# A change to a kernel

A Trainium2 kernel in raw Bass. Each change is traced through the code before it is run; then its result is given, and at the end why.

## The inputs

The reference program's inputs, by name, type and shape:

~~~text
L0_attn_x: float32 [16, 256, 128]
L0_attn_Wq: float32 [128, 128]
L0_attn_bq: float32 [128]
L0_attn_Wk: float32 [128, 32]
L0_attn_bk: float32 [32]
L0_attn_Wv: float32 [128, 32]
L0_attn_bv: float32 [32]
L0_attn_Wo: float32 [128, 128]
L0_attn_bo: float32 [128]
L0_attn_g1: float32 [128]
L0_attn_b1: float32 [128]
L0_attn_Wf1: float32 [128, 512]
L0_attn_bf1: float32 [512]
L0_attn_Wf2: float32 [512, 128]
L0_attn_bf2: float32 [128]
L0_attn_g2: float32 [128]
L0_attn_b2: float32 [128]
L0_ffn_gate_w: float32 [8, 128]
L0_ffn_w1: float32 [8, 448, 128]
L0_ffn_w2: float32 [8, 128, 448]
L0_ffn_w3: float32 [8, 448, 128]
~~~

## The kernel

This version passes the check below. Parts that the changes do not touch are left out, as marked.

~~~python
from contextlib import ExitStack
import numpy as np
import concourse.bass as bass
from concourse import mybir
P = 128
B, T, D = 16, 256, 128
NTOK = B * T
NT = NTOK // P
TPB = T // P
NH, NKV, HD = 16, 4, 8
G = NH // NKV
WIN = 32
NBLK = T // WIN
KW = 2 * WIN
DFF = 512
FC = DFF // P
E, FE = 8, 448
# ... lines 18 to 24 stand in the diff
VW = NKV * HD + NKV
NEG = -1e30
def layer(nc, x, wqkv, bqkv, wo, bo, g1, b1, g2, b2, wf1, bf1, wf2, bf2, gate, w1, w3, w2,
          ident, cosf, sinf, maskadd, qmask, vmask, tri, rev, tilegrid, xs, ys, out):
    F32, BF16, I32 = mybir.dt.float32, mybir.dt.bfloat16, mybir.dt.int32
    ALU, ACT, AX = mybir.AluOpType, mybir.ActivationFunctionType, mybir.AxisListType
    ds = bass.ds
    ctx = ExitStack()
    with ctx:
# ... lines 34 to 39 left out
        x1_sb = sb("x1_sb", [P, NT, D])
        h2T_sb = sb("h2T_sb", [P, NTOK])
        w1_sb = sb("w1_sb", [P, E * ESTRIDE])
        w3_sb = sb("w3_sb", [P, E * ESTRIDE])
        w2_sb = sb("w2_sb", [FP, E * ESTRIDE])
        wqkv_sb = sb("wqkv_sb", [P, 192])
        bqkv_sb = sb("bqkv_sb", [P, 192])
        wo_sb = sb("wo_sb", [P, D])
        bo_sb = sb("bo_sb", [P, D])
        bf2_sb = sb("bf2_sb", [P, D])
        wf1_sb = sb("wf1_sb", [P, DFF])
        wf2_sb = sb("wf2_sb", [P, FC, D])
        cols_sb = sb("cols_sb", [P, 4 + FC])
        gate_sb = sb("gate_sb", [P, E])
        ident_sb = sb("ident_sb", [P, P])
        identb_sb = sb("identb_sb", [P, P], BF16)
        maskb_sb = sb("maskb_sb", [P, NBLK * KW], BF16)
# ... lines 57 to 99 left out
        mult = sb("mult", [P, NT, 2])
# ... lines 101 to 103 left out
        te = sb("te", [P, SLOT_TILES], I32)
        past = table(SLOT_TILES * 7)
        hbuf = sb("hbuf", [P, TPB, D])
        hT = sb("hT", [P, T])
        qkb = sb("qkb", [P, TPB, 160])
        vb = sb("vb", [P, TPB, G, 32])
        ra = sb("ra", [P, TPB, 160])
        rb = sb("rb", [P, TPB, 160])
        qr = sb("qr", [P, TPB, P])
        kr = sb("kr", [P, TPB, G, 32])
        kT = sb("kT", [P, 2, WIN + T])
        qbd = sb("qbd", [P, 2, NBLK, NKV, WIN])
        vt = sb("vt", [P, T])
        vbd = sb("vbd", [P, 2, NBLK + 1, VW])
        rmax = sb("rmax", [P, G, NBLK])
        S = sb("S", [P, G, NBLK * KW])
        pT = arena.rearrange("p (b n g q) -> p b n g q", b=2, n=2 * NBLK, g=G)
        rsum = sb("rsum", [P, NBLK, NKV])
        on = sb("on", [P, T])
        outT = sb("outT", [P, T])
# ... lines 124 to 127 left out
        h2 = sb("h2", [P, TPB, D])
        xstage = sb("xstage", [P, TPB, D])
        istage = sb("istage", [P, TPB, 2], I32)
        xsb = sb("xsb", [P, 2, D])
        xsT = sb("xsT", [P, 2, P])
        act1 = sb("act1", [P, 2, FE])
        inter = sb("inter", [P, 2, FE])
        iT = xnT[0:FP]
        ysb = sb("ysb", [P, 2, D])
        gT = arena.rearrange("p (b c n) -> p b c n", b=2, c=FC)
        gidx = sb("gidx", [P, 2, 8], I32)
# ... lines 139 to 144 stand in the diff
        xs_zeroed = sem("xs_zeroed")
        stats_a, aggr_a, rstd_a, var_a = sem("stats_a"), sem("aggr_a"), sem("rstd_a"), sem("var_a")
        xn_ready, stats_b, aggr_b, rstd_b, var_b = (sem("xn_ready"), sem("stats_b"), sem("aggr_b"),
                                                    sem("rstd_b"), sem("var_b"))
# ... lines 149 to 155 left out
        h_ready, hT_psum, hT_ready, qkv_psum, qkv_biased = (sem("h_ready"), sem("hT_psum"), sem("hT_ready"),
                                                            sem("qkv_psum"), sem("qkv_biased"))
        rope_parts, rope_ready, heads_psum, kT_ready, qbd_ready = (sem("rope_parts"), sem("rope_ready"),
                                                                   sem("heads_psum"), sem("kT_ready"), sem("qbd_ready"))
        vt_ready, vbd_ready, scores_psum, rowmax_ready, shifted = (sem("vt_ready"), sem("vbd_ready"),
                                                                   sem("scores_psum"), sem("rowmax_ready"), sem("shifted"))
        exp_ready, pT_ready, pv_psum, rsum_ready, pv_normed = (sem("exp_ready"), sem("pT_ready"), sem("pv_psum"),
                                                               sem("rsum_ready"), sem("pv_normed"))
        outT_ready, wo_psum, x1_ready, stats_2, aggr_2, var_2, rstd_2 = (
            sem("outT_ready"), sem("wo_psum"), sem("x1_ready"), sem("stats_2"), sem("aggr_2"), sem("var_2"), sem("rstd_2"))
        h2_ready, h2T_psum, h2T_ready = sem("h2_ready"), sem("h2T_psum"), sem("h2T_ready")
        staged, scattered = sem("staged"), [sem(f"scattered{i}") for i in range(TPB)]
        slots_in = [sem(f"slots_in{i}") for i in range(2)]
        xsT_psum, xsT_ready, h1_psum, h3_psum = sem("xsT_psum"), sem("xsT_ready"), sem("h1_psum"), sem("h3_psum")
        silu_ready, inter_ready, iT_psum, iT_ready = sem("silu_ready"), sem("inter_ready"), sem("iT_psum"), sem("iT_ready")
        y_psum, y_ready, y_stored = sem("y_psum"), sem("y_ready"), [sem(f"y_stored{i}") for i in range(2)]
# ... lines 172 to 175 left out
        g1c, b1c, g2c, b2c = (cols_sb[:, i:i + 1] for i in range(4))
# ... lines 177 to 189 left out
        def exists(b):
            return not isinstance(b, int) or 0 <= b < B
        def some(n):
            return not isinstance(n, int) or n > 0
        block = ctx.enter_context(nc.Block())
        @block.sync
        def _(sp):
            xv = x.rearrange("(t p) d -> p t d", p=P)
            for i in range(2):
                half = slice(i * NT // 2, (i + 1) * NT // 2)
                sp.dma_start(x_sb[:, half, :], xv[:, half, :]).then_inc(x_in[i], 16)
# ... lines 201 to 206 left out
            for dst, src in small:
                sp.dma_start(dst, src).then_inc(small_in, 16)
            sp.wait_ge(zeros_set, 1)
            xz = xs.rearrange("(p r) d -> p (r d)", p=P)
            for r0 in range(0, SLOT_TILES, 8):
                n = min(8, SLOT_TILES - r0) * D
                sp.dma_start(xz[:, r0 * D:r0 * D + n], zero_sb[:, 0:n]).then_inc(xs_zeroed, 16)
            for dst, src in ((w1_sb, w1), (w3_sb, w3), (w2_sb, w2)):
                sp.dma_start(dst, src).then_inc(weights_in, 16)
            for p in range(TPB):
                sp.wait_ge(scattered[p], 2 * 16 * B)
            def load_slots(j, p, first=False):
                if not first:
                    sp.wait_ge(xsT_psum, j - 1)
                sp.dma_start(xsb[:, p, :], xs[ds(j * P, P), :]).then_inc(slots_in[p], 16)
            def store_rows(j, p):
                sp.wait_ge(y_ready, j + 1)
# ... lines 224 to 236 stand in the diff
                for p in range(2):
                    sp.wait_ge(combined, 2 * i + p + 1)
                    sp.dma_start(ov[:, ds((2 * i + p) * 4, 4), :], osb[:, p]).then_inc(stored[p], 16)
            for p in range(2):
                sp.wait_ge(stored[p], 16 * GROUPS_A // 2)
        @block.gpsimd
        def _(pool):
# ... lines 244 to 256 left out
            def group_a2(g, p):
# ... lines 258 to 262 left out
                nc.gpsimd.tensor_copy(mu2_sb[:, ds(g * 4, 4)], mvB[:, p, :, 0]).then_inc(rstd_b, 1)
# ... lines 264 to 275 left out
            def rope(b):
                pool.wait_ge(qkv_biased, b + 1)
# ... lines 278 to 283 left out
                nc.gpsimd.tensor_tensor(r4[:, :, 1, :], q4[:, :, 0, :], s4[:, :, 1, :], ALU.mult).then_inc(rope_parts, 1)
# ... lines 285 to 298 left out
            def scatter(b):
                for t in range(TPB):
                    if some(b):
                        pool.wait_ge(scattered[t], 2 * 16 * b)
                    nc.gpsimd.tensor_copy(xstage[:, t, :], xn_sb[:, ds(b * TPB + t, 1), :].rearrange("p a d -> p (a d)"))
                    nc.gpsimd.tensor_copy(istage[:, t, :],
                                          slot[:, ds(b * TPB + t, 1), :].rearrange("p a d -> p (a d)")).then_inc(staged, 1)
                    wait_apart_pool("staged", staged, b * TPB + t + 1)
                    for c in range(2):
# ... lines 308 to 328 stand in the diff
            pool.wait_ge(x1_ready, B)
            flat = "p t d -> p (t d)"
            nc.gpsimd.tensor_tensor(x_sb.rearrange(flat), x_sb.rearrange(flat), x1_sb.rearrange(flat),
                                    ALU.add).then_inc(resid_part, 1)
            pool.wait_ge(resid_part, 1)
            nc.gpsimd.tensor_tensor(x_sb, x_sb, bc(bf2_sb.rearrange("p (a d) -> p a d", a=1), [P, NT, D]),
                                    ALU.add).then_inc(resid_ready, 1)
            for p in range(2):
                pool.wait_ge(y_stored[p], 16 * ((SLOT_TILES + 1 - p) // 2))
            def gather(i, p, first):
# ... lines 339 to 341 left out
                nc.gpsimd.tensor_copy(gidx[:, p, :], slot[:, ds(4 * i, 4), :].rearrange("p t c -> p (t c)")).then_inc(gidx_ready, 1)
# ... lines 343 to 353 left out
        def _(dve):
# ... lines 355 to 395 left out
            def keep_scores(g, p):
                dve.wait_ge(gate_psum, g + 1)
                nc.vector.tensor_copy(sc[:, ds(4 * g, 4), :].rearrange("p t e -> p (t e)"),
                                      bank[2 + p][:, 0:4 * E]).then_inc(gate_kept, 1)
# ... lines 400 to 473 left out
            nc.vector.tensor_scalar(te, tef, float(ESTRIDE), None, ALU.mult).then_inc(experts_ready, 1)
# ... lines 475 to 478 left out
            nc.vector.reciprocal(mult, mult).then_inc(mult_ready, 1)
            def h_of(b):
                if some(b):
                    dve.wait_ge(hT_psum, b)
                for t in range(TPB):
                    row = ds(b * TPB + t, 1)
                    last = nc.vector.tensor_scalar(
                        hbuf[:, t, :], xn_sb[:, row, :].rearrange("p a d -> p (a d)"),
                        mu2_sb[:, row], rs2_sb[:, row], ALU.subtract, ALU.mult)
                last.then_inc(h_ready, 1)
            def bias(b):
                dve.wait_ge(qkv_psum, b + 1)
# ... lines 491 to 497 stand in the diff
                    last = nc.vector.tensor_tensor(
                        vb[:, t], bc(src[:, t, 160:192].rearrange("p (a c) -> p a c", a=1), [P, G, 32]),
                        bc(bqkv_sb[:, 160:192].rearrange("p (a c) -> p a c", a=1), [P, G, 32]), ALU.add)
                last.then_inc(qkv_biased, 1)
            def values_T(b):
# ... lines 503 to 509 stand in the diff
                    dve.wait_ge(pv_psum, b - 1)
                nc.vector.tensor_tensor(
                    vbd[:, p, 1:NBLK + 1, 0:NKV * HD], vt.rearrange("p (n c) -> p n c", n=NBLK),
# ... lines 513 to 519 stand in the diff
                if some(b):
                    dve.wait_ge(pT_ready, G * b + g - (G - 1))
                nc.vector.tensor_tensor(S[:, g, :].rearrange("p (n k) -> p n k", k=KW), src,
                                        bc(rmax[:, g, :].rearrange("p (n a) -> p n a", a=1), [P, NBLK, KW]),
                                        ALU.subtract).then_inc(shifted, 1)
            def weights_T(b, p, g):
                dve.wait_ge(exp_ready, G * b + g + 1)
                if some(b - 1):
                    dve.wait_ge(pv_psum, b - 1)
# ... lines 529 to 535 stand in the diff
                    on.rearrange("p (n h d) -> p n h d", h=NKV, d=HD),
                    pv[:, :, 0:NKV * HD].rearrange("p n (h d) -> p n h d", d=HD),
                    bc(rsum.rearrange("p n (h a) -> p n h a", a=1), [P, NBLK, NKV, HD]), ALU.mult).then_inc(pv_normed, 1)
                dve.wait_ge(pv_normed, b + 1)
                nc.vector.transpose(outT, on).then_inc(outT_ready, 1)
# ... lines 541 to 547 stand in the diff
                    last = nc.vector.bn_stats(st2[:, t, :], x1_sb[:, ds(b * TPB + t, 1), :].rearrange("p a d -> p (a d)"))
                last.then_inc(stats_2, 1)
                if some(b):
                    dve.wait_ge(h2_ready, b)
                wait_apart_dve("stats_2", stats_2, b + 1)
                for t in range(TPB):
                    nc.vector.bn_aggr(mv2[:, t, :], st2[:, t, :]).then_inc(aggr_2, 1)
            def h2_of(b):
                dve.wait_ge(rstd_2, b + 1)
                if some(b):
                    dve.wait_ge(h2T_psum, b)
                for t in range(TPB):
                    last = nc.vector.tensor_scalar(
# ... lines 561 to 592 stand in the diff
            dve.wait_ge(consts_set, 2)
            h_of(0)
            h_of(1)
            bias(0)
# ... lines 597 to 636 stand in the diff
                for c in range(2):
                    for t in range(4):
                        last = nc.vector.scalar_tensor_tensor(
                            osb[:, p, t, :], grow[:, p, 2 * t + c, :],
                            mult[:, ds(4 * i + t, 1), :].rearrange("p a c -> p (a c)")[:, c:c + 1],
                            osb[:, p, t, :], ALU.mult, ALU.add)
# ... lines 643 to 653 left out
        def _(act):
            act.dma_start(maskb_sb, maskadd).then_inc(mask_in, 16)
            def keep_xn(g, p):
                act.wait_ge(xn_ready, g + 1)
                nc.scalar.activation(xn_sb[:, ds(4 * g, 4), :].rearrange("p t d -> p (t d)"),
                                     xnst[:, p].rearrange("p t d -> p (t d)"), ACT.Copy).then_inc(xn_kept, 1)
            def take_xnT(g, p, first):
# ... lines 661 to 663 left out
                nc.scalar.activation(xnT[:, p, :], bank[p], ACT.Copy).then_inc(xnT_ready, 1)
# ... lines 665 to 672 left out
            nc.scalar.activation(dist, dist, ACT.Exp, scale=-1.0).then_inc(route_exp, 1)
            act.wait_ge(small_in, 16 * N_SMALL)
            def take_hT(b):
# ... lines 676 to 768 stand in the diff
            with act.Fori(1, GROUPS_A // 2) as i:
                for p in range(2):
                    gelu(2 * i + p, p, False)
        @block.tensor
        def _(pe):
            def transpose_xn(g, p, first):
# ... lines 775 to 806 left out
            nc.tensor.matmul(bank[6][:, 256:512], ones_sb, flat, start=True, stop=True).then_inc(ranks_psum, 1)
            def transpose_h(b):
                pe.wait_ge(h_ready, b + 1)
# ... lines 810 to 978 stand in the diff
                if not first:
# ... lines 980 to 986 stand in the diff
            for p in range(2):
                up(p + 1, False)
                down(p, p, True)
            with pe.Fori(1, GROUPS_A // 2 - 1) as i:
# ... lines 991 to 997 left out
def constants():
    f32 = np.float32
    p = np.arange(P)
    half = HD // 2
# ... lines 1002 to 1020 left out
def laid_out(i):
    def rows(v):
        return np.broadcast_to(v, (P, v.shape[0]))
    heads = (NKV, G, HD)
# ... lines 1025 to 1064 left out
~~~

## The check

Each version is built for the chip and then run in the instruction-level simulator with its race detector on. The run must end, and the outputs must be finite and agree with the reference within bounds. A version can fail by a data race, a semaphore race, a deadlock, NaN or inf, wrong values, a read of memory that it has not written, or a refusal by the build. The simulator fills memory that was never written with NaN and refuses most reads of bytes that still belong to an earlier tile.

## Change 1, to the kernel above

~~~diff
--- before.py
+++ after.py
@@ -18,7 +18,10 @@
 EC = 4
 FP = FE // EC
 ESTRIDE = 512
-SLOT_TILES = (2 * NTOK + E * (P - 1)) // P
+LEAD = 4
+TILES = 6
+SLOT_TILES = TILES * (B - LEAD)
+assert SLOT_TILES >= (2 * NTOK + E * (P - 1)) // P
 EPS = 1e-5
 JITTER2 = 0.02
 GROUPS_A = NT // 4
@@ -139,6 +142,8 @@
         grow = S.rearrange("p g (a d) -> p (g a) d", d=D).rearrange("p (b n) d -> p b n d", b=2)
         osb = zero_sb.rearrange("p (b t d) -> p b t d", b=2, t=4)
         bank = [ctx.enter_context(nc.psum_tensor(f"bank{i}", [P, 512], F32))[:] for i in range(8)]
+        qkv_bank, turn_bank = bank[2], bank[3]
+        h1_bank, h3_bank, iT_bank, y_bank = bank[4:8]
         small_in, x_in, weights_in = sem("small_in"), [sem(f"x_in{i}") for i in range(2)], sem("weights_in")
         mask_in = sem("mask_in")
         zeros_set, pool_consts, consts_set = sem("zeros_set"), sem("pool_consts"), sem("consts_set")
@@ -224,13 +229,12 @@
                 sp.dma_start(ys[ds(j * P, P), :], ysb[:, p, :]).then_inc(y_stored[p], 16)
             load_slots(0, 0, first=True)
             load_slots(1, 1, first=True)
-            load_slots(2, 0)
-            with sp.Fori(0, (SLOT_TILES - 3) // 2) as i:
+            with sp.Fori(0, (SLOT_TILES - 2) // 2) as i:
+                load_slots(2 * i + 2, 0)
+                store_rows(2 * i, 0)
                 load_slots(2 * i + 3, 1)
-                store_rows(2 * i, 0)
-                load_slots(2 * i + 4, 0)
                 store_rows(2 * i + 1, 1)
-            for j in range(SLOT_TILES - 3, SLOT_TILES):
+            for j in range(SLOT_TILES - 2, SLOT_TILES):
                 store_rows(j, j % 2)
             ov = out.rearrange("(t p) d -> p t d", p=P)
             with sp.Fori(0, GROUPS_A // 2) as i:
@@ -308,21 +312,21 @@
                         nc.gpsimd.indirect_dma_start(
                             xs, bass.IndirectOffsetOnAxis(ap=istage[:, t, c:c + 1], axis=0), xstage[:, t, :], None
                         ).then_inc(scattered[t], 16)
-            def step(k):
+            def step(k, scatters=0):
                 if exists(k - 2):
                     rstd2_of(k - 2)
                 if exists(k + 2):
                     rope(k + 2)
-                if exists(k):
-                    scatter(k)
+                for b in range(scatters * k, scatters * (k + 1) if scatters else 0):
+                    scatter(b)
             pool.wait_ge(xn_kept, GROUPS_A)
             rope(0)
             rope(1)
             pool.wait_ge(slots_ready, 1)
             pool.wait_ge(xs_zeroed, 16 * ((SLOT_TILES + 7) // 8))
-            for k in range(3):
-                step(k)
-            with pool.Fori(3, B - 3) as k:
+            for k in range(LEAD):
+                step(k, scatters=B // LEAD)
+            with pool.Fori(LEAD, B - 3) as k:
                 step(k)
             for k in range(B - 3, B + 2):
                 step(k)
@@ -491,7 +495,7 @@
                 if some(b):
                     dve.wait_ge(rope_ready, b)
                     dve.wait_ge(heads_psum, b)
-                src = bank[4][:, 0:TPB * 192].rearrange("p (t c) -> p t c", t=TPB)
+                src = qkv_bank[:, 0:TPB * 192].rearrange("p (t c) -> p t c", t=TPB)
                 nc.vector.tensor_tensor(qkb, src[:, :, 0:160],
                                         bc(bqkv_sb[:, 0:160].rearrange("p (a c) -> p a c", a=1), [P, TPB, 160]), ALU.add)
                 for t in range(TPB):
@@ -503,7 +507,7 @@
                 dve.wait_ge(heads_psum, b + 1)
                 if some(b):
                     dve.wait_ge(vbd_ready, b)
-                nc.vector.transpose(vt, bank[6][:, 0:T]).then_inc(vt_ready, 1)
+                nc.vector.transpose(vt, qkv_bank[:, 0:T]).then_inc(vt_ready, 1)
             def values(b, p):
                 dve.wait_ge(vt_ready, b + 1)
                 if some(b - 1):
@@ -513,7 +517,7 @@
                     bc(vmask_sb[:, 0:NKV * HD].rearrange("p (a c) -> p a c", a=1), [P, NBLK, NKV * HD]),
                     ALU.mult).then_inc(vbd_ready, 1)
             def shift(b, g):
-                src = bank[g].rearrange("p (n k) -> p n k", k=KW)
+                src = bank[g % 2].rearrange("p (n k) -> p n k", k=KW)
                 dve.wait_ge(scores_psum, G * b + g + 1)
                 nc.vector.tensor_reduce(rmax[:, g, :], src, AX.X, ALU.max).then_inc(rowmax_ready, 1)
                 dve.wait_ge(rowmax_ready, G * b + g + 1)
@@ -529,7 +533,7 @@
                 nc.vector.transpose(pT[:, p, :, g, :], S[:, g, :].rearrange("p (n q) -> p n q", q=WIN)).then_inc(pT_ready, 1)
             def norm(b):
                 dve.wait_ge(pv_psum, b + 1)
-                pv = bank[7][:, 0:NBLK * VW].rearrange("p (n c) -> p n c", c=VW)
+                pv = turn_bank[:, 0:NBLK * VW].rearrange("p (n c) -> p n c", c=VW)
                 nc.vector.reciprocal(rsum, pv[:, :, NKV * HD:VW]).then_inc(rsum_ready, 1)
                 dve.wait_ge(rsum_ready, b + 1)
                 nc.vector.tensor_tensor(
@@ -541,7 +545,7 @@
             def residual(b):
                 dve.wait_ge(wo_psum, b + 1)
                 rows = ds(b * TPB, TPB)
-                nc.vector.tensor_tensor(x1_sb[:, rows, :], bank[6][:, T:2 * T].rearrange("p (t d) -> p t d", t=TPB),
+                nc.vector.tensor_tensor(x1_sb[:, rows, :], qkv_bank[:, T:2 * T].rearrange("p (t d) -> p t d", t=TPB),
                                         x1_sb[:, rows, :], ALU.add).then_inc(x1_ready, 1)
                 wait_apart_dve("x1_ready", x1_ready, b + 1)
                 for t in range(TPB):
@@ -561,32 +565,65 @@
                         h2[:, t, :], x1_sb[:, ds(b * TPB + t, 1), :].rearrange("p a d -> p (a d)"),
                         mv2[:, t, 0:1], rstd2[:, t:t + 1], ALU.subtract, ALU.mult)
                 last.then_inc(h2_ready, 1)
-            def step(k, p):
+            def gated(j, p):
+                dve.wait_ge(h3_psum, j + 1)
+                dve.wait_ge(silu_ready, j + 1)
+                if some(j - 1):
+                    dve.wait_ge(iT_psum, j - 1)
+                nc.vector.tensor_tensor(inter[:, p, :], h3_bank[:, 0:FE], act1[:, p, :], ALU.mult).then_inc(inter_ready, 1)
+            def inter_T(j, p):
+                dve.wait_ge(iT_psum, j + 1)
+                if some(j - 1):
+                    dve.wait_ge(y_psum, j - 1)
+                nc.vector.tensor_copy(iT[:, p, :], iT_bank[0:FP, :]).then_inc(iT_ready, 1)
+            def step(k, p, j=None):
+                def tile_gated(i):
+                    if j is not None:
+                        gated(j + i, i % 2)
+                def tile_T(i):
+                    if j is not None:
+                        inter_T(j + i, i % 2)
                 if exists(k - 2):
                     norm(k - 2)
-                if exists(k):
-                    values(k, p)
-                    shift(k, 0)
-                    shift(k, 1)
-                    weights_T(k, p, 0)
-                if exists(k - 2):
-                    residual(k - 2)
-                if exists(k):
-                    shift(k, 2)
-                    weights_T(k, p, 1)
-                if exists(k + 2):
-                    bias(k + 2)
-                if exists(k + 1):
-                    values_T(k + 1)
+                tile_gated(0)
+                if exists(k - 1):
+                    weights_T(k - 1, 1 - p, 0)
+                    weights_T(k - 1, 1 - p, 1)
+                tile_T(0)
                 if exists(k + 3):
                     h_of(k + 3)
                 if exists(k):
+                    shift(k, 0)
+                tile_gated(1)
+                if exists(k + 2):
+                    bias(k + 2)
+                if exists(k - 1):
+                    weights_T(k - 1, 1 - p, 2)
+                tile_T(1)
+                if exists(k):
+                    shift(k, 1)
+                tile_gated(2)
+                if exists(k - 2):
+                    residual(k - 2)
+                if exists(k - 1):
+                    weights_T(k - 1, 1 - p, 3)
+                tile_T(2)
+                if exists(k):
+                    shift(k, 2)
+                tile_gated(3)
+                if exists(k + 1):
+                    values_T(k + 1)
+                tile_T(3)
+                if exists(k):
                     shift(k, 3)
-                    weights_T(k, p, 2)
+                tile_gated(4)
                 if exists(k - 2):
                     h2_of(k - 2)
-                if exists(k):
-                    weights_T(k, p, 3)
+                tile_T(4)
+                tile_gated(5)
+                if exists(k + 1):
+                    values(k + 1, 1 - p)
+                tile_T(5)
             dve.wait_ge(xn_kept, GROUPS_A)
             dve.wait_ge(rstd_b, GROUPS_A)
             dve.wait_ge(xb_kept, GROUPS_A)
@@ -597,40 +634,22 @@
             h_of(2)
             bias(1)
             values_T(0)
-            for k in range(3):
+            values(0, 0)
+            for k in range(LEAD):
                 step(k, k % 2)
-            with dve.Fori(0, (B - 6) // 2) as i:
-                step(2 * i + 3, 1)
-                step(2 * i + 4, 0)
-            for k in range(B - 3, B + 2):
+            step(LEAD, LEAD % 2, 0)
+            with dve.Fori(0, (B - 4 - LEAD) // 2) as i:
+                step(2 * i + LEAD + 1, (LEAD + 1) % 2, (2 * i + 1) * TILES)
+                step(2 * i + LEAD + 2, LEAD % 2, (2 * i + 2) * TILES)
+            for k in range(B - 3, B):
+                step(k, k % 2, (k - LEAD) * TILES)
+            for k in range(B, B + 2):
                 step(k, k % 2)
-            def gated(j, p, first):
-                dve.wait_ge(h3_psum, j + 1)
-                dve.wait_ge(silu_ready, j + 1)
-                if not first:
-                    dve.wait_ge(iT_psum, j - 1)
-                nc.vector.tensor_tensor(inter[:, p, :], bank[2 + p][:, 0:FE], act1[:, p, :], ALU.mult).then_inc(inter_ready, 1)
-            def inter_T(j, p, first):
-                dve.wait_ge(iT_psum, j + 1)
-                if not first:
-                    dve.wait_ge(y_psum, j - 1)
-                nc.vector.tensor_copy(iT[:, p, :], bank[4 + p][0:FP, :]).then_inc(iT_ready, 1)
-            gated(0, 0, True)
-            gated(1, 1, True)
-            inter_T(0, 0, True)
-            gated(2, 0, False)
-            inter_T(1, 1, True)
-            with dve.Fori(0, (SLOT_TILES - 3) // 2) as i:
-                gated(2 * i + 3, 1, False)
-                inter_T(2 * i + 2, 0, False)
-                gated(2 * i + 4, 0, False)
-                inter_T(2 * i + 3, 1, False)
-            inter_T(SLOT_TILES - 1, 0, False)
             def finish(i, p, first):
                 dve.wait_ge(down_psum, i + 1)
                 if not first:
                     dve.wait_ge(stored[p], 8 * (i - p))
-                nc.vector.tensor_tensor(osb[:, p], bank[4 + p].rearrange("p (t d) -> p t d", t=4),
+                nc.vector.tensor_tensor(osb[:, p], bank[p].rearrange("p (t d) -> p t d", t=4),
                                         x_sb[:, ds(4 * i, 4), :], ALU.add).then_inc(ff_added, 1)
                 dve.wait_ge(ff_added, i + 1)
                 dve.wait_ge(gathered[p], 64 * (i - p) + 128)
@@ -676,93 +695,85 @@
                 act.wait_ge(hT_psum, b + 1)
                 if some(b):
                     act.wait_ge(qkv_psum, b)
-                nc.scalar.activation(hT, bank[7][:, T:2 * T], ACT.Identity, bias=b1c, scale=g1c).then_inc(hT_ready, 1)
+                nc.scalar.activation(hT, turn_bank[:, T:2 * T], ACT.Identity, bias=b1c, scale=g1c).then_inc(hT_ready, 1)
             def take_h2T(b):
                 act.wait_ge(h2T_psum, b + 1)
-                nc.scalar.activation(h2T_sb[:, ds(b * T, T)], bank[7][:, 0:T], ACT.Identity, bias=b2c, scale=g2c
+                nc.scalar.activation(h2T_sb[:, ds(b * T, T)], turn_bank[:, 0:T], ACT.Identity, bias=b2c, scale=g2c
                                      ).then_inc(h2T_ready, 1)
             def take_keys(b, p):
                 act.wait_ge(heads_psum, b + 1)
                 if some(b - 1):
                     act.wait_ge(scores_psum, G * (b - 1))
-                nc.scalar.activation(kT[:, p, WIN:WIN + T], bank[5][:, T:2 * T], ACT.Copy).then_inc(kT_ready, 1)
+                nc.scalar.activation(kT[:, p, WIN:WIN + T], turn_bank[:, T:2 * T], ACT.Copy).then_inc(kT_ready, 1)
             def take_queries(b, p):
                 for h in range(NKV):
-                    last = nc.scalar.activation(qbd[:, p, :, h, :], bank[5][:, 0:T].rearrange("p (n q) -> p n q", q=WIN),
+                    last = nc.scalar.activation(qbd[:, p, :, h, :], turn_bank[:, 0:T].rearrange("p (n q) -> p n q", q=WIN),
                                                 ACT.Copy, scale=qmask_sb[:, h:h + 1])
                 last.then_inc(qbd_ready, 1)
             def exps(b, g):
                 act.wait_ge(shifted, G * b + g + 1)
                 nc.scalar.activation(S[:, g, :], S[:, g, :], ACT.Exp).then_inc(exp_ready, 1)
-            def step(k, p):
-                if exists(k):
-                    for g in range(3):
-                        exps(k, g)
+            def take_xsT(j, p):
+                act.wait_ge(xsT_psum, j + 1)
+                if some(j - 1):
+                    act.wait_ge(h3_psum, j - 1)
+                nc.scalar.activation(xsT[:, p, :], y_bank[:, D:D + P], ACT.Copy).then_inc(xsT_ready, 1)
+            def silu(j, p):
+                act.wait_ge(h1_psum, j + 1)
+                if some(j - 1):
+                    act.wait_ge(inter_ready, j - 1)
+                nc.scalar.activation(act1[:, p, :], h1_bank[:, 0:FE], ACT.Silu).then_inc(silu_ready, 1)
+            def take_y(j, p):
+                act.wait_ge(y_psum, j + 1)
+                if some(j - 1):
+                    act.wait_ge(y_stored[p], 8 * (j - p))
+                nc.scalar.activation(ysb[:, p, :], y_bank[:, 0:D], ACT.Copy).then_inc(y_ready, 1)
+            def step(k, p, j=None):
+                def tile(i):
+                    if j is not None:
+                        silu(j + i, i % 2)
+                        if some(j + i):
+                            take_y(j + i - 1, 1 - i % 2)
+                        if not (isinstance(j, int) and j + i + 1 == SLOT_TILES):
+                            take_xsT(j + i + 1, 1 - i % 2)
+                for i in range(3):
+                    tile(i)
                 if exists(k + 1):
                     take_keys(k + 1, 1 - p)
+                    take_queries(k + 1, 1 - p)
+                tile(3)
                 if exists(k + 3):
                     take_hT(k + 3)
                 if exists(k - 3):
                     take_h2T(k - 3)
-                if exists(k + 1):
-                    take_queries(k + 1, 1 - p)
+                tile(4)
+                tile(5)
                 if exists(k):
-                    exps(k, 3)
+                    for g in range(G):
+                        exps(k, g)
             take_hT(0)
             take_hT(1)
             take_hT(2)
             take_keys(0, 0)
             take_queries(0, 0)
-            for k in range(3):
+            for k in range(LEAD):
                 step(k, k % 2)
-            with act.Fori(0, (B - 6) // 2) as i:
-                step(2 * i + 3, 1)
-                step(2 * i + 4, 0)
-            for k in range(B - 3, B + 3):
+            take_xsT(0, 0)
+            step(LEAD, LEAD % 2, 0)
+            with act.Fori(0, (B - 4 - LEAD) // 2) as i:
+                step(2 * i + LEAD + 1, (LEAD + 1) % 2, (2 * i + 1) * TILES)
+                step(2 * i + LEAD + 2, LEAD % 2, (2 * i + 2) * TILES)
+            for k in range(B - 3, B):
+                step(k, k % 2, (k - LEAD) * TILES)
+            take_y(SLOT_TILES - 1, 1)
+            for k in range(B, B + 3):
                 step(k, k % 2)
-            def take_xsT(j, p, first):
-                act.wait_ge(xsT_psum, j + 1)
-                if not first:
-                    act.wait_ge(h3_psum, j - 1)
-                nc.scalar.activation(xsT[:, p, :], bank[7][:, 0:P], ACT.Copy).then_inc(xsT_ready, 1)
-            def silu(j, p, first):
-                act.wait_ge(h1_psum, j + 1)
-                if not first:
-                    act.wait_ge(inter_ready, j - 1)
-                nc.scalar.activation(act1[:, p, :], bank[p][:, 0:FE], ACT.Silu).then_inc(silu_ready, 1)
-            def take_y(j, p, first):
-                act.wait_ge(y_psum, j + 1)
-                if not first:
-                    act.wait_ge(y_stored[p], 8 * (j - p))
-                nc.scalar.activation(ysb[:, p, :], bank[6][:, 0:D], ACT.Copy).then_inc(y_ready, 1)
-            def mstep(j, p, early=False):
-                silu(j + 1, 1 - p, early)
-                take_y(j - 1, 1 - p, early)
-                take_xsT(j + 2, p, False)
-            take_xsT(0, 0, True)
-            take_xsT(1, 1, True)
-            silu(0, 0, True)
-            silu(1, 1, True)
-            take_xsT(2, 0, False)
-            silu(2, 0, False)
-            take_y(0, 0, True)
-            take_xsT(3, 1, False)
-            silu(3, 1, False)
-            take_y(1, 1, True)
-            take_xsT(4, 0, False)
-            with act.Fori(1, (SLOT_TILES - 3) // 2) as i:
-                mstep(2 * i + 1, 1)
-                mstep(2 * i + 2, 0)
-            n = SLOT_TILES - 1
-            silu(n, n % 2, False)
-            for j in (n - 2, n - 1, n):
-                take_y(j, j % 2, False)
             def gelu(i, p, first):
                 for c in range(FC):
                     act.wait_ge(up_psum, FC * i + c + 1)
                     if not first:
                         act.wait_ge(down_psum, i - 1)
-                    nc.scalar.activation(gT[:, p, c, :], bank[c], ACT.Gelu, bias=cols_sb[:, 4 + c:5 + c]
+                    nc.scalar.activation(gT[:, p, c, :], bank[4 + c], ACT.Gelu, bias=cols_sb[:, 4 + c:5 + c]
                                          ).then_inc(gelu_ready, 1)
             for p in range(2):
                 gelu(p, p, True)
@@ -810,169 +821,194 @@
                 if some(b):
                     pe.wait_ge(hT_ready, b)
                 for t in range(TPB):
-                    last = nc.tensor.transpose(bank[7][:, T + t * P:T + (t + 1) * P], hbuf[:, t, :], ident_sb)
+                    last = nc.tensor.transpose(turn_bank[:, T + t * P:T + (t + 1) * P], hbuf[:, t, :], ident_sb)
                 last.then_inc(hT_psum, 1)
             def qkv(b):
                 pe.wait_ge(hT_ready, b + 1)
                 if some(b):
                     pe.wait_ge(qkv_biased, b)
+                if some(b - 1):
+                    pe.wait_ge(vt_ready, b - 1)
+                if some(b - 4):
+                    pe.wait_ge(x1_ready, b - 4)
                 for t in range(TPB):
-                    last = nc.tensor.matmul(bank[4][:, t * 192:(t + 1) * 192], hT[:, t * P:(t + 1) * P], wqkv_sb,
+                    last = nc.tensor.matmul(qkv_bank[:, t * 192:(t + 1) * 192], hT[:, t * P:(t + 1) * P], wqkv_sb,
                                             start=True, stop=True)
                 last.then_inc(qkv_psum, 1)
-            def heads(b):
-                pe.wait_ge(qkv_biased, b + 1)
+            def heads(b, qkv_out, hT_out):
+                pe.wait_ge(qkv_biased, qkv_out)
                 pe.wait_ge(rope_ready, b + 1)
-                if some(b):
-                    pe.wait_ge(kT_ready, b)
-                    pe.wait_ge(qbd_ready, b)
-                    pe.wait_ge(vt_ready, b)
+                pe.wait_ge(hT_ready, hT_out)
                 if some(b - 2):
+                    pe.wait_ge(pv_normed, b - 2)
                     pe.wait_ge(x1_ready, b - 2)
                 for t in range(TPB):
                     cols = slice(t * P, (t + 1) * P)
-                    nc.tensor.transpose(bank[5][:, cols], qr[:, t, :], ident_sb)
-                    nc.tensor.transpose(bank[5][:, T + t * P:T + (t + 1) * P], kr[:, t].rearrange("p g c -> p (g c)"), ident_sb)
-                    last = nc.tensor.transpose(bank[6][:, cols], vb[:, t].rearrange("p g c -> p (g c)"), ident_sb)
+                    nc.tensor.transpose(turn_bank[:, cols], qr[:, t, :], ident_sb)
+                    nc.tensor.transpose(turn_bank[:, T + t * P:T + (t + 1) * P], kr[:, t].rearrange("p g c -> p (g c)"), ident_sb)
+                    last = nc.tensor.transpose(qkv_bank[:, cols], vb[:, t].rearrange("p g c -> p (g c)"), ident_sb)
                 last.then_inc(heads_psum, 1)
-            def scores(b, p, groups):
-                pe.wait_ge(qbd_ready, b + 1)
-                pe.wait_ge(kT_ready, b + 1)
-                for g in groups:
-                    if some(b):
-                        pe.wait_ge(shifted, G * b + g - (G - 1))
-                    nc.tensor.matmul(bank[g], identb_sb, maskb_sb, start=True, stop=False)
-                    rows = slice(g * 32, (g + 1) * 32)
-                    for n in range(NBLK):
-                        last = nc.tensor.matmul(bank[g][:, n * KW:(n + 1) * KW], qbd[rows, p, n].rearrange("p h q -> p (h q)"),
-                                                kT[rows, p, n * WIN:n * WIN + KW], start=False, stop=(n == NBLK - 1))
-                    last.then_inc(scores_psum, 1)
+            def scores(b, p, g):
+                if g == 0:
+                    pe.wait_ge(qbd_ready, b + 1)
+                    pe.wait_ge(kT_ready, b + 1)
+                if some(G * b + g - 1):
+                    pe.wait_ge(shifted, G * b + g - 1)
+                nc.tensor.matmul(bank[g % 2], identb_sb, maskb_sb, start=True, stop=False)
+                rows = slice(g * 32, (g + 1) * 32)
+                for n in range(NBLK):
+                    last = nc.tensor.matmul(bank[g % 2][:, n * KW:(n + 1) * KW], qbd[rows, p, n].rearrange("p h q -> p (h q)"),
+                                            kT[rows, p, n * WIN:n * WIN + KW], start=False, stop=(n == NBLK - 1))
+                last.then_inc(scores_psum, 1)
             def transpose_h2(b):
                 pe.wait_ge(h2_ready, b + 1)
                 if some(b):
                     pe.wait_ge(h2T_ready, b)
                 for t in range(TPB):
-                    last = nc.tensor.transpose(bank[7][:, t * P:(t + 1) * P], h2[:, t, :], ident_sb)
+                    last = nc.tensor.transpose(turn_bank[:, t * P:(t + 1) * P], h2[:, t, :], ident_sb)
                 last.then_inc(h2T_psum, 1)
-            def attend(b, p, hT_out, h2T_out):
-                pe.wait_ge(pT_ready, G * b + G)
-                pe.wait_ge(vbd_ready, b + 1)
-                pe.wait_ge(hT_ready, hT_out)
-                if some(h2T_out):
-                    pe.wait_ge(h2T_ready, h2T_out)
-                for n in range(NBLK):
-                    for half in range(2):
-                        last = nc.tensor.matmul(bank[7][:, n * VW:(n + 1) * VW],
-                                                pT[:, p, 2 * n + half].rearrange("p g q -> p (g q)"),
-                                                vbd[:, p, n + half, :], start=(half == 0), stop=(half == 1))
-                last.then_inc(pv_psum, 1)
-            def project(b, vt_out):
+            def attend(b, p, half, hT_out, h2T_out):
+                if half == 0:
+                    pe.wait_ge(pT_ready, G * b + G)
+                    pe.wait_ge(vbd_ready, b + 1)
+                    pe.wait_ge(hT_ready, hT_out)
+                    if some(h2T_out):
+                        pe.wait_ge(h2T_ready, h2T_out)
+                for n in range(half * NBLK // 2, (half + 1) * NBLK // 2):
+                    for i in range(2):
+                        last = nc.tensor.matmul(turn_bank[:, n * VW:(n + 1) * VW],
+                                                pT[:, p, 2 * n + i].rearrange("p g q -> p (g q)"),
+                                                vbd[:, p, n + i, :], start=(i == 0), stop=(i == 1))
+                if half == 1:
+                    last.then_inc(pv_psum, 1)
+            def project(b, qkv_out):
                 pe.wait_ge(outT_ready, b + 1)
-                pe.wait_ge(vt_ready, vt_out)
+                pe.wait_ge(qkv_biased, qkv_out)
+                pe.wait_ge(vt_ready, b + 3 if exists(b + 2) else B)
                 if some(b):
                     pe.wait_ge(x1_ready, b)
                 for t in range(TPB):
-                    last = nc.tensor.matmul(bank[6][:, T + t * P:T + (t + 1) * P], outT[:, t * P:(t + 1) * P], wo_sb,
+                    last = nc.tensor.matmul(qkv_bank[:, T + t * P:T + (t + 1) * P], outT[:, t * P:(t + 1) * P], wo_sb,
                                             start=True, stop=True)
                 last.then_inc(wo_psum, 1)
-            def step(k, p):
+            def expert_of(j):
+                return pe.value_load(te[0:1, ds(j, 1)], min_val=0, max_val=(E - 1) * ESTRIDE)
+            def transpose_xs(j, p):
+                pe.wait_ge(slots_in[p], 8 * (j - p) + 16)
+                if some(j):
+                    pe.wait_ge(xsT_ready, j)
+                if some(j - 1):
+                    pe.wait_ge(y_ready, j - 1)
+                nc.tensor.transpose(y_bank[:, D:D + P], xsb[:, p, :], ident_sb).then_inc(xsT_psum, 1)
+            def up_products(j, p):
+                at = expert_of(j)
+                pe.wait_ge(xsT_ready, j + 1)
+                if some(j):
+                    pe.wait_ge(silu_ready, j)
+                    pe.wait_ge(inter_ready, j)
+                nc.tensor.matmul(h1_bank[:, 0:FE], xsT[:, p, :], w1_sb[:, ds(at, FE)], start=True, stop=True).then_inc(h1_psum, 1)
+                nc.tensor.matmul(h3_bank[:, 0:FE], xsT[:, p, :], w3_sb[:, ds(at, FE)], start=True, stop=True).then_inc(h3_psum, 1)
+            def transpose_inter(j, p):
+                pe.wait_ge(inter_ready, j + 1)
+                if some(j):
+                    pe.wait_ge(iT_ready, j)
+                for c in range(EC):
+                    last = nc.tensor.transpose(iT_bank[0:FP, c * P:(c + 1) * P], inter[:, p, c * FP:(c + 1) * FP], ident_sb)
+                last.then_inc(iT_psum, 1)
+            def down_product(j, p, xsT_out):
+                at = expert_of(j)
+                pe.wait_ge(iT_ready, j + 1)
+                pe.wait_ge(xsT_ready, xsT_out)
+                if some(j):
+                    pe.wait_ge(y_ready, j)
+                for c in range(EC):
+                    last = nc.tensor.matmul(y_bank[:, 0:D], iT[:, p, c * P:(c + 1) * P], w2_sb[:, ds(at + c * P, P)],
+                                            start=(c == 0), stop=(c == EC - 1))
+                last.then_inc(y_psum, 1)
+            def step(k, p, j=None):
+                def tile_up(i):
+                    if j is not None:
+                        up_products(j + i, i % 2)
+                        if some(j + i):
+                            down_product(j + i - 1, 1 - i % 2, j + i + 1)
+                def tile_T(i):
+                    if j is not None:
+                        transpose_inter(j + i, i % 2)
+                        if not (isinstance(j, int) and j + i + 1 == SLOT_TILES):
+                            transpose_xs(j + i + 1, 1 - i % 2)
+                qkv_out = k + 3 if exists(k + 2) else B
+                hT_out = k + 4 if exists(k + 3) else B
+                tile_up(0)
                 if exists(k):
-                    scores(k, p, (0, 1))
-                if exists(k - 2):
-                    project(k - 2, k + 1 if exists(k) else B)
-                if exists(k):
-                    scores(k, p, (2,))
+                    scores(k, p, 0)
+                tile_T(0)
                 if exists(k + 2):
                     qkv(k + 2)
+                tile_up(1)
+                if exists(k):
+                    scores(k, p, 1)
+                tile_T(1)
+                if exists(k - 2):
+                    project(k - 2, qkv_out)
+                tile_up(2)
+                if exists(k):
+                    scores(k, p, 2)
+                tile_T(2)
                 if exists(k + 1):
-                    heads(k + 1)
-                if exists(k - 2):
+                    heads(k + 1, qkv_out, k + 3 if exists(k + 2) else B)
+                tile_up(3)
+                if exists(k):
+                    scores(k, p, 3)
+                tile_T(3)
+                if exists(k + 1):
+                    pe.wait_ge(kT_ready, k + 2)
+                    pe.wait_ge(qbd_ready, k + 2)
+                elif exists(k - 2):
                     pe.wait_ge(pv_normed, k - 1)
                 if exists(k - 3):
                     transpose_h2(k - 3)
                 if exists(k + 3):
                     transpose_h(k + 3)
-                if exists(k):
-                    scores(k, p, (3,))
+                tile_up(4)
                 if exists(k - 1):
-                    attend(k - 1, 1 - p, k + 4 if exists(k + 3) else B, k - 2)
+                    attend(k - 1, 1 - p, 0, hT_out, k - 2)
+                tile_T(4)
+                tile_up(5)
+                if exists(k - 1):
+                    attend(k - 1, 1 - p, 1, hT_out, k - 2)
+                tile_T(5)
             pe.wait_ge(mask_in, 16)
             transpose_h(0)
             qkv(0)
             transpose_h(1)
             qkv(1)
             transpose_h(2)
-            heads(0)
-            for k in range(3):
+            heads(0, 2, 3)
+            pe.wait_ge(kT_ready, 1)
+            pe.wait_ge(qbd_ready, 1)
+            for k in range(LEAD):
                 step(k, k % 2)
-            with pe.Fori(0, (B - 6) // 2) as i:
-                step(2 * i + 3, 1)
-                step(2 * i + 4, 0)
-            for k in range(B - 3, B + 3):
-                step(k, k % 2)
-            pe.wait_ge(shifted, G * B)
-            pe.wait_ge(x1_ready, B)
-            pe.wait_ge(h2T_ready, B)
             pe.wait_ge(experts_ready, 1)
             pe.wait_ge(weights_in, 48)
-            def expert_of(j):
-                return pe.value_load(te[0:1, ds(j, 1)], min_val=0, max_val=(E - 1) * ESTRIDE)
-            def transpose_xs(j, p, first):
-                pe.wait_ge(slots_in[p], 8 * (j - p) + 16)
-                pe.wait_ge(xsT_ready, j)
-                nc.tensor.transpose(bank[7][:, 0:P], xsb[:, p, :], ident_sb).then_inc(xsT_psum, 1)
-            def up_products(j, p, first):
-                at = expert_of(j)
-                pe.wait_ge(xsT_ready, j + 1)
-                if not first:
-                    pe.wait_ge(silu_ready, j - 1)
-                    pe.wait_ge(inter_ready, j - 1)
-                nc.tensor.matmul(bank[p][:, 0:FE], xsT[:, p, :], w1_sb[:, ds(at, FE)], start=True, stop=True).then_inc(h1_psum, 1)
-                nc.tensor.matmul(bank[2 + p][:, 0:FE], xsT[:, p, :], w3_sb[:, ds(at, FE)], start=True, stop=True).then_inc(h3_psum, 1)
-            def transpose_inter(j, p, first):
-                pe.wait_ge(inter_ready, j + 1)
-                if not first:
-                    pe.wait_ge(iT_ready, j - 1)
-                for c in range(EC):
-                    last = nc.tensor.transpose(bank[4 + p][0:FP, c * P:(c + 1) * P], inter[:, p, c * FP:(c + 1) * FP], ident_sb)
-                last.then_inc(iT_psum, 1)
-            def down_product(j, p):
-                at = expert_of(j)
-                pe.wait_ge(iT_ready, j + 1)
-                pe.wait_ge(y_ready, j)
-                for c in range(EC):
-                    last = nc.tensor.matmul(bank[6][:, 0:D], iT[:, p, c * P:(c + 1) * P], w2_sb[:, ds(at + c * P, P)],
-                                            start=(c == 0), stop=(c == EC - 1))
-                last.then_inc(y_psum, 1)
-            def mstep(j, p, early=False):
-                up_products(j + 1, 1 - p, False)
-                down_product(j - 1, 1 - p)
-                transpose_inter(j, p, early)
-                transpose_xs(j + 2, p, False)
-            transpose_xs(0, 0, True)
-            transpose_xs(1, 1, True)
-            up_products(0, 0, True)
-            up_products(1, 1, True)
-            transpose_inter(0, 0, True)
-            transpose_xs(2, 0, False)
-            mstep(1, 1, early=True)
-            mstep(2, 0)
-            with pe.Fori(1, (SLOT_TILES - 3) // 2) as i:
-                mstep(2 * i + 1, 1)
-                mstep(2 * i + 2, 0)
-            n = SLOT_TILES - 1
-            up_products(n, n % 2, False)
-            down_product(n - 2, n % 2)
-            transpose_inter(n - 1, 1 - n % 2, False)
-            down_product(n - 1, 1 - n % 2)
-            transpose_inter(n, n % 2, False)
-            down_product(n, n % 2)
+            transpose_xs(0, 0)
+            step(LEAD, LEAD % 2, 0)
+            with pe.Fori(0, (B - 4 - LEAD) // 2) as i:
+                step(2 * i + LEAD + 1, (LEAD + 1) % 2, (2 * i + 1) * TILES)
+                step(2 * i + LEAD + 2, LEAD % 2, (2 * i + 2) * TILES)
+            for k in range(B - 3, B):
+                step(k, k % 2, (k - LEAD) * TILES)
+            down_product(SLOT_TILES - 1, 1, SLOT_TILES)
+            for k in range(B, B + 3):
+                step(k, k % 2)
             pe.wait_ge(y_ready, SLOT_TILES)
+            pe.wait_ge(h2T_ready, B)
+            pe.wait_ge(x1_ready, B)
+            pe.wait_ge(shifted, G * B)
             def up(i, first):
                 for c in range(FC):
                     if not first:
                         pe.wait_ge(gelu_ready, FC * i + c - (FC - 1))
-                    nc.tensor.matmul(bank[c], wf1_sb[:, c * P:(c + 1) * P], h2T_sb[:, ds(i * 512, 512)],
+                    nc.tensor.matmul(bank[4 + c], wf1_sb[:, c * P:(c + 1) * P], h2T_sb[:, ds(i * 512, 512)],
                                      start=True, stop=True).then_inc(up_psum, 1)
             def down(i, p, first):
                 pe.wait_ge(gelu_ready, FC * i + FC)
@@ -980,7 +1016,7 @@
                     pe.wait_ge(ff_added, i - 1)
                 for t in range(4):
                     for c in range(FC):
-                        last = nc.tensor.matmul(bank[4 + p][:, t * D:(t + 1) * D], gT[:, p, c, t * P:(t + 1) * P],
+                        last = nc.tensor.matmul(bank[p][:, t * D:(t + 1) * D], gT[:, p, c, t * P:(t + 1) * P],
                                                 wf2_sb[:, c, :], start=(c == 0), stop=(c == FC - 1))
                 last.then_inc(down_psum, 1)
             up(0, True)
~~~

### Trace

**Step 1. The hunks, in order.**
- Constants: `LEAD = 4`, `TILES = 6`, `SLOT_TILES = 72` (was 71), with an assert.
- Banks named: `qkv_bank` = 2, `turn_bank` = 3, `h1_bank` to `y_bank` = 4 to 7.
- SP: loop over `(SLOT_TILES - 2) // 2`, using `xsT_psum`, `y_ready`, `slots_in`, `y_stored`.
- Pool: four scatters in each of steps 0 to 3, then none.
- DVE: `bias`, `values_T` and `residual` read `qkv_bank`; `norm` reads `turn_bank`; `shift` reads `bank[g % 2]`.
- DVE step reordered, with expert tiles merged in; `values(0, 0)` joins the prologue; `finish` reads `bank[p]`.
- ACT: new source banks, step reordered with `silu`, `take_y`, `take_xsT`; GELU reads `bank[4 + c]`.
- PE: `qkv`, `heads`, `scores`, `attend`, `project` get new waits and banks; expert tiles merged; `up` and `down` swap banks.

**Step 2. Tile count and SP.** (2*4096 + 8*127)//128 = 71 and 6*12 = 72, so the assert holds. Zeroing takes 9 DMAs, and Pool waits for 16*((72+7)//8) = 144, which is 9*16. SP trip i = 0 loads tiles 2 and 3; i = 34 loads 70 and 71 and stores 68 and 69; the tail stores 70 and 71. Pool later waits 16*36 on each `y_stored`, which matches 36 stores per parity. How hidden lines size the tables and the DRAM tensor is not printed.

**Step 3. Does `y_bank` collide between PE and ACT?** At tile J, PE issues `down_product(J-1, ..., J+1)`, which waits `xsT_ready` >= J+1, so `take_xsT(J)` is over. It then issues `transpose_xs(J+1)`, which waits `y_ready` >= J, so `take_y(J-1)` is over. The two sides exclude each other at bank level, as the Trainium skill's page on PSUM demands.

**Step 4. Expert double buffers.** `xsT` reuse is covered by `h3_psum >= j - 1`, `act1` by `inter_ready >= j - 1`, `inter` by `iT_psum >= j - 1`, `iT` by `y_psum >= j - 1`. The single banks h1 and h3 are held by `silu_ready >= j` and `inter_ready >= j`; the iT bank by `iT_ready >= j`. Steps 4 to 15 cover j = 0, 6, ..., 66, so the last tile is 71. All of these counts fit.

**Step 5. `turn_bank`.** In step k, PE issues `heads(k+1)`, then waits `kT_ready` and `qbd_ready` >= k+2, then transposes h2 and h. ACT runs `take_hT(k+3)` first, and its `hT_psum` wait covers both transposes, so it does not read while PE writes the other half. `attend` waits for both readers, and `heads` waits `pv_normed` >= k-1. No overlap appears here.

**Step 6. `qkv_bank`, as bank protection.** Bank 2 now holds the QKV product (columns 0:384), the transposed values (0:256) and the projection (256:512). PE order in step k is `qkv(k+2)`, `project(k-2)`, `heads(k+1)`. DVE order is `bias(k+2)`, `residual(k-2)`, `values_T(k+1)`. For safety, `project` and `heads` wait `qkv_biased` >= k+3, meaning `bias(k+2)` has read the bank. The overwrite itself is guarded. The question left is whether `bias(k+2)` can finish before `heads(k+1)`.

**Step 7. Bias against heads in the prologue.** PE runs `transpose_h(0)`, `qkv(0)`, `transpose_h(1)`, `qkv(1)`, `transpose_h(2)`, `heads(0, 2, 3)`. The last begins with `pe.wait_ge(qkv_biased, qkv_out)`, with `qkv_out` = 2.
The only printed increment of `qkv_biased` is `last.then_inc(qkv_biased, 1)`, once per `bias(b)`; the `qkb` instruction in the same function carries none. Value 2 therefore needs `bias(1)` complete.
DVE runs `h_of(0)`, `h_of(1)`, `bias(0)`, `h_of(2)`, `bias(1)`. Inside `bias(1)`, `some(1)` is true, so it executes `dve.wait_ge(rope_ready, b)` and `dve.wait_ge(heads_psum, b)` with b = 1.
`heads_psum` is incremented only by `last.then_inc(heads_psum, 1)` at the end of `heads`. Value 1 needs `heads(0)`, which is behind the wait for value 2 of `qkv_biased`. `bias(1)` waits for `heads(0)`, and `heads(0)` waits for `bias(1)`.

**Step 8. Could anything break the cycle?** The `heads_psum` wait protects `vb`, which `heads(0)` transposes and `bias(1)` overwrites; `vb` has shape `[P, TPB, G, 32]`, with no second buffer. The diff leaves that wait as context. The former `heads(b)` waited only `b + 1` = 1, which `bias(0)` supplies, since the QKV product and the transposed values then lay in different banks. No other engine increments either semaphore in the printed lines.

**Step 9. Progress up to that point.** `h_of(1)` needs `hT_psum` 1, supplied. `qkv(1)` needs `hT_ready` 2 and `qkv_biased` 1, both supplied. `transpose_h(2)` needs `h_ready` 3 from `h_of(2)`, which precedes `bias(1)`, and `hT_ready` 2. ACT takes hT 0 to 2, then stops in `take_keys(0, 0)` on `heads_psum` 1. Pool does `rope(0)` and stops in `rope(1)` on `qkv_biased` 2. SP loads, zeroes, then stops on `scattered`, as no scatter has been issued. All five streams stand still.

**Step 10. The steady state repeats it.** With k = 5, `heads(6, 8, 8)` waits `qkv_biased` 8, so `bias(7)`; `bias(7)` waits `heads_psum` 7, so `heads(6)`. This is not a slip of the prologue constant alone.

**Step 11. Earlier faults before the stall?** `transpose_h(0)` now writes bank 3, where `keep_scores` read the gate products. It waits `h_ready` 1, produced on DVE after the routing work that used the kept scores. Bank 2 is first written after `hT_ready`. No earlier race shows in the printed lines.

**Step 12. Remaining places.** `grow` aliases `S`, and expert stores can now end before attention does; `pool.wait_ge(x1_ready, B)` comes before the gathers, and `residual(15)` follows every read of `S`. `up` in banks 4 to 7 follows `y_ready` 72, and `down` in banks 0 and 1 follows `shifted` 64. Both close.

**Step 13. Forecast.** The circular wait between `bias(1)` and `heads(0)` holds on every schedule and is met in the prologue, before any new expert tile runs. The run should stop with the engines waiting on each other.

Verdict before the run: it deadlocks (chance of passing: 2 in 100).

### Result

The version deadlocked.

~~~text
DeadlockException: Deadlock detected!
simulate(): machine quiescent with 27 timeline(s) still parked — deadlock:
  core 0 I-1357: parked on SemWait { wait: SyncWait { sync_type: semaphore, id: 139, ant_name: Some("heads_psum"), wait_mode: sem_ge_imm, wait_value: Some(1), wait_reg: None }, receive_overhead_ns: 7 }
  core 0 I-2702: parked on SemWait { wait: SyncWait { sync_type: semaphore, id: 139, ant_name: Some("heads_psum"), wait_mode: sem_ge_imm, wait_value: Some(1), wait_reg: None }, receive_overhead_ns: 8 }
[cut]
~~~

## Trying a fix

Step 7 found it: the printed waits for `heads_psum` 1 fit `bias(1)` and ACT's `take_keys(0, 0)`; other timelines are cut. A repair needs a second `vb`, chosen by parity, so `bias` waits only for `heads(b - 2)`. `h2T_sb`'s last block can lend space.

~~~diff
--- before.py
+++ after.py
@@ -110,5 +110,6 @@
         hT = sb("hT", [P, T])
         qkb = sb("qkb", [P, TPB, 160])
-        vb = sb("vb", [P, TPB, G, 32])
+        vb = (sb("vb", [P, TPB, G, 32]),
+              h2T_sb[:, NTOK - T:NTOK].rearrange("p (t g c) -> p t g c", t=TPB, g=G))
         ra = sb("ra", [P, TPB, 160])
         rb = sb("rb", [P, TPB, 160])
@@ -491,9 +492,10 @@
                         mu2_sb[:, row], rs2_sb[:, row], ALU.subtract, ALU.mult)
                 last.then_inc(h_ready, 1)
-            def bias(b):
+            def bias(b, p):
                 dve.wait_ge(qkv_psum, b + 1)
                 if some(b):
                     dve.wait_ge(rope_ready, b)
-                    dve.wait_ge(heads_psum, b)
+                if some(b - 1):
+                    dve.wait_ge(heads_psum, b - 1)
                 src = qkv_bank[:, 0:TPB * 192].rearrange("p (t c) -> p t c", t=TPB)
                 nc.vector.tensor_tensor(qkb, src[:, :, 0:160],
@@ -501,5 +503,5 @@
                 for t in range(TPB):
                     last = nc.vector.tensor_tensor(
-                        vb[:, t], bc(src[:, t, 160:192].rearrange("p (a c) -> p a c", a=1), [P, G, 32]),
+                        vb[p][:, t], bc(src[:, t, 160:192].rearrange("p (a c) -> p a c", a=1), [P, G, 32]),
                         bc(bqkv_sb[:, 160:192].rearrange("p (a c) -> p a c", a=1), [P, G, 32]), ALU.add)
                 last.then_inc(qkv_biased, 1)
@@ -597,5 +599,5 @@
                 tile_gated(1)
                 if exists(k + 2):
-                    bias(k + 2)
+                    bias(k + 2, p)
                 if exists(k - 1):
                     weights_T(k - 1, 1 - p, 2)
@@ -631,7 +633,7 @@
             h_of(0)
             h_of(1)
-            bias(0)
+            bias(0, 0)
             h_of(2)
-            bias(1)
+            bias(1, 1)
             values_T(0)
             values(0, 0)
@@ -836,5 +838,5 @@
                                             start=True, stop=True)
                 last.then_inc(qkv_psum, 1)
-            def heads(b, qkv_out, hT_out):
+            def heads(b, p, qkv_out, hT_out):
                 pe.wait_ge(qkv_biased, qkv_out)
                 pe.wait_ge(rope_ready, b + 1)
@@ -847,5 +849,5 @@
                     nc.tensor.transpose(turn_bank[:, cols], qr[:, t, :], ident_sb)
                     nc.tensor.transpose(turn_bank[:, T + t * P:T + (t + 1) * P], kr[:, t].rearrange("p g c -> p (g c)"), ident_sb)
-                    last = nc.tensor.transpose(qkv_bank[:, cols], vb[:, t].rearrange("p g c -> p (g c)"), ident_sb)
+                    last = nc.tensor.transpose(qkv_bank[:, cols], vb[p][:, t].rearrange("p g c -> p (g c)"), ident_sb)
                 last.then_inc(heads_psum, 1)
             def scores(b, p, g):
@@ -956,5 +958,5 @@
                 tile_T(2)
                 if exists(k + 1):
-                    heads(k + 1, qkv_out, k + 3 if exists(k + 2) else B)
+                    heads(k + 1, 1 - p, qkv_out, k + 3 if exists(k + 2) else B)
                 tile_up(3)
                 if exists(k):
@@ -984,5 +986,5 @@
             qkv(1)
             transpose_h(2)
-            heads(0, 2, 3)
+            heads(0, 0, 2, 3)
             pe.wait_ge(kT_ready, 1)
             pe.wait_ge(qbd_ready, 1)
~~~

`bias(1)` no longer needs `heads(0)`, and `bias(k + 2)` needs only `heads(k)`, issued a step earlier, so both cycles open. The odd buffer adds no SBUF: `take_h2T(15)` fills those columns only after PE has issued `transpose_h2(15)`, behind `heads(15)`. The risk is a left-out line that still uses the end of `h2T_sb` as scratch, or a later fault in the merged expert steps that the stall hid. Both look less likely than a pass. Chance of passing: 76 in 100.

The patched version passed the check.

The run confirms that the second `vb` opens the cycle in the prologue and in the steady steps, and that the end of `h2T_sb` was free, which was a guess about left-out lines; it was not run on a chip. The patch cures the fault and gives up no part of the change. "A repair needs a second `vb`" is too strong: by the code, issuing `heads(b)` before `qkv(b + 1)` on PE and `values_T(b)` before `bias(b + 1)` on DVE, with waits to match, would open the cycle too.

## Why change 1 failed

The deciding rule comes from the code: a wait cannot be met if an increment that it needs sits behind a second wait that the first one blocks.

Before the change the QKV product and the transposed values lay in different banks, so `heads(b)` needed no bias later than `bias(b)`. The single `vb` could then make `bias(b + 1)` wait for `heads(b)` without a cycle. Sharing `qkv_bank`, with `qkv(b + 1)` issued before `heads(b)`, made `heads(b)` wait for `bias(b + 1)` as well, and `vb` had no second buffer to free `bias(b + 1)` from `heads(b)`.

A chip would hang too: the Trainium skill's page on debugging hangs lists unsatisfiable semaphore waits as a cause. That was not run.

The trace in hindsight. The forecast was right, and step 7 decided it. The result settles the doubt in step 8 about a hidden increment: nothing raised `heads_psum` to 1.

Step 10 holds at k = 5 by the code, but that later stall was never reached. Steps 2, 8 and 11 leaned partly on left-out lines (table sizes, other increments, routing work). The first run stopped in the prologue and did not exercise the race arguments of steps 3, 4, 5 and 12. The patched version ran through those places and passed.

To carry over. When a change adds a wait or raises its count, as here to protect a bank that two PSUM buffers now share, follow the awaited instruction to its own waits and to those ahead of it on its engine, and check that none needs, directly or through others, an instruction behind the new wait. Do this first for the prologue, with real counts.
